# A change to a kernel

A Trainium2 kernel in raw Bass. Each change is traced through the code before it is run; then its result is given, and at the end why.

## The inputs

From the reference program:

~~~python
kernel_name = 'mk_cond_seq_d4_seqx_r8_96ba7b'
~~~

The reference program's inputs, by name, type and shape:

~~~text
x: float32 [16, 128, 128]
itok_B_0_7: int32 [16]
itok_B_6_14: int32 [16]
condB_theta: float32 [16]
condB_phi: float32 [16]
itok_B_0_15: int32 [16]
L0_cond_Wi: float32 [8, 128, 512]
L0_cond_bi: float32 [8, 512]
L0_cond_Wo: float32 [8, 512, 128]
L0_cond_bo: float32 [8, 128]
L0_cond_gamma: float32 [8, 128]
L0_cond_beta: float32 [8, 128]
L1_cond_ln_g: float32 [128]
L1_cond_ln_b: float32 [128]
L1_cond_subj_emb: float32 [32, 64]
L1_cond_hyp_w1: float32 [64, 128]
L1_cond_hyp_b1: float32 [128]
L1_cond_hyp_w2: float32 [128, 128]
L1_cond_hyp_b2: float32 [128]
L1_cond_sty_w1: float32 [128, 64]
L1_cond_sty_b1: float32 [64]
L1_cond_sty_w2: float32 [64, 256]
L1_cond_sty_b2: float32 [256]
L1_cond_router_w: float32 [128, 8]
L1_cond_exp_w1: float32 [8, 128, 512]
L1_cond_exp_b1: float32 [8, 512]
L1_cond_exp_w2: float32 [8, 512, 128]
L1_cond_exp_b2: float32 [8, 128]
L3_cond_down_W: float32 [32, 128]
L3_cond_down_b: float32 [32]
L3_cond_up_W: float32 [128, 32]
L3_cond_up_b: float32 [128]
L3_cond_expert_W: float32 [16, 32, 32]
L3_cond_expert_b: float32 [16, 32]
L3_cond_domain_emb: float32 [16, 32]
L3_cond_ln_gamma: float32 [128]
L3_cond_ln_beta: float32 [128]
~~~

## The kernel

This version passes the check below. Parts that the changes do not touch are left out, as marked.

~~~python
from contextlib import ExitStack
import concourse.bass as bass
from concourse import mybir
F32 = mybir.dt.float32
BF16 = mybir.dt.bfloat16
I32 = mybir.dt.int32
U32 = mybir.dt.uint32
ALU = mybir.AluOpType
ACT = mybir.ActivationFunctionType
AX = mybir.AxisListType
P = 128
ROUND = 12582912.0
TWO_PI_HI = 6.28125
TWO_PI_LO = 0.0019353071795864769
PI = 3.1415925
def small_layout(sizes):
    at, cols = {}, 0
    for name, width in sizes:
        at[name] = (cols, width)
        cols += width
    return at, cols
def conditional_layers_kernel(nc, x, ids3, l0_wi, l0_wo, l0_rows, small_in, exp_w1, exp_w2, exp_b2,
                              l3_w, l3_rows, out, small_sizes, subjects):
    NB, S, D = x.shape
    E0, _, FF = l0_wi.shape
    E1 = exp_w1.shape[0]
    at, small_cols = small_layout(small_sizes)
    NS = subjects
    SE, SH, SM = (at[name][1] for name in ("emb", "hyp_w1", "sty_w1"))
    E3, A, _ = l3_w.shape
    FC = FF // P
    GS = 4
    NG = NB // GS
    GW = GS * D
    TOPK = 2
    HALVES = 2
    HB = NB // HALVES
    HG = NG // HALVES
    KT = TOPK * HB
    BL = (TOPK * HB * S + E1 * (P - 1)) // P
    NBLK = HALVES * BL
    MT = E3 + 2
    W0_SLOTS = 6
    RING, YRING, TRING, WRING = 16, 4, 3, 6
    LEAD = 11
    WARM_START = (4, 3, 4)
    UNITS = [(GS * g, GS) for g in range(HG)] + [(b, 2) for b in range(GS * HG, NB, 2)]
    NU = len(UNITS)
    assert S == P and D == P and GW == 512 and FC * P == 512
    h_dram = [nc.dram_tensor(f"h_rows{h}", (HB * P, D), F32, kind="Internal").ap() for h in range(HALVES)]
    y_dram = [nc.dram_tensor(f"slot_rows{h}", (BL * P, D), F32, kind="Internal").ap() for h in range(HALVES)]
    with ExitStack() as ctx:
        def sb(name, shape, dt=F32):
            return ctx.enter_context(nc.sbuf_tensor(name, shape, dt))
        def sem(name):
            return ctx.enter_context(nc.semaphore(name))
        bank = [ctx.enter_context(nc.psum_tensor(f"bank{i}", [P, 512], F32)) for i in range(8)]
# ... lines 58 to 83 left out
        S_SIGN = col["sign"]
# ... lines 85 to 112 left out
        rw = part("router_w", P)
# ... lines 114 to 129 left out
        film = sb("film", [P, 2, 6, GS])
        hT = sb("hT", [P, 2, GW])
        h_row = sb("h_row", [P, 2, GS, D])
        top_v = sb("top_v", [P, NB, 8])
        top_i = sb("top_i", [P, GS, 8], U32)
        pick = [sb(f"pick{h}", [P, TOPK, E1, HB], BF16) for h in range(HALVES)]
        both = [sb(f"both{h}", [P, E1, HB], BF16) for h in range(HALVES)]
# ... lines 137 to 140 left out
        blk_start = sb("blk_start", [P, E1])
        slot_e = sb("slot_e", [P, TOPK, E1, HB])
        slot = sb("slot", [P, KT])
        slot_i = sb("slot_i", [P, HALVES, KT], I32)
        blk_of = sb("blk_of", [P, KT])
        blk_of_bf = sb("blk_of_bf", [P, KT], BF16)
        in_blk = sb("in_blk", [P, KT])
        hot_in = sb("hot_in", [P, KT, P], BF16)
        hot_blk = sb("hot_blk", [P, KT, 2, BL], BF16)
        hot_tmp = sb("hot_tmp", [P, KT, BL], BF16)
        src_p = sb("src_p", [P, BL])
        src_i = sb("src_i", [P, NBLK], I32)
        exp_cmp = sb("exp_cmp", [1, BL, E1])
        exp_f = sb("exp_f", [1, BL])
        exp_i = sb("exp_i", [1, NBLK], I32)
        soft = sb("soft", [P, NB, 8])
        soft_in = sb("soft_in", [P, NB, 8])
        soft_s = sb("soft_s", [P, 4, NB])
        gates = sb("gates", [P, TOPK, NB])
# ... lines 160 to 167 left out
        dwT_sw = part("down_T_swapped", P)
        uwT = part("up_T", A)
        b3 = part("l3_b", E3)
        e3 = part("l3_emb", E3)
        w3 = sb("w3", [A, E3, A])
        c3 = sb("c3", [A, MT])
        bias3 = sb("bias3", [MT, D])
# ... lines 175 to 198 left out
        earlier = lambda u: next(v for v in range(u - 1, -1, -1)
                                 if place(v) <= place(u) < place(v) + UNITS[v][1]) if UNITS[u][0] >= 2 * GS else None
# ... lines 201 to 211 left out
        l_w3 = sem("l_w3")
# ... lines 213 to 220 left out
        vc = sem("vc")
# ... lines 222 to 236 left out
        a_gelu = sem("a_gelu")
# ... lines 238 to 245 left out
        a_hT = sem("a_hT")
        p_warm = sem("p_warm")
        p_logit = sem("p_logit")
        p_rt = sem("p_rt")
        v_top = sem("v_top")
        a_hrow = sem("a_hrow")
# ... lines 252 to 262 left out
        p_m3 = sem("p_m3")
        a_m3 = sem("a_m3")
# ... lines 265 to 286 left out
            def __init__(self, eng, s):
                self.eng, self.s, self.n = eng, s, 0
            def do(self, ins):
                self.n += 1
                return ins.then_inc(self.s, 1)
            def settle(self):
                self.eng.wait_ge(self.s, self.n)
            def wait_for(self, count):
                self.eng.wait_ge(self.s, count)
        block = ctx.enter_context(nc.Block())
        row = lambda ap: ap.rearrange("(o n) -> o n", o=1)
        x_bank = bank[0]
        up_bank = lambda i: bank[1 + i % 2]
        down_bank = lambda g: bank[3 + g % 2]
        z_bank = lambda g: bank[5] if g % 2 == 0 else bank[0]
        logit_bank, row_bank, inv_bank = bank[6], bank[7], bank[5]
        RANK = HB * E1
        rank_in = logit_bank[:, P:P + RANK]
        rank_all = logit_bank[:, P + RANK:P + 2 * RANK]
        y_bank = lambda n: bank[3 + n % 2][:, 0:D]
        got_bank = lambda n: bank[3 + n % 2][:, P:2 * P]
        m3_bank = (bank[0], bank[1], bank[2], bank[7])
        pro = bank[7]
        q_se, q_h1, q_h2, q_s1, q_ga, q_be, q_bo = (pro[:, NB * i:NB * (i + 1)] for i in range(7))
        q_c3 = pro[0:A, 7 * NB:7 * NB + MT]
        q_bias3 = bank[5][0:MT, 0:D]
        uT_bank = (bank[5], bank[5], bank[5], bank[3], bank[5], bank[3])
        dn3_bank = (bank[6], bank[6], bank[6], bank[4], bank[6], bank[4])
        o3_bank = (bank[7], bank[0], bank[1], bank[2], bank[7], bank[0])
        used_by = lambda banks, u: [v for v in range(u) if banks[v] is banks[u]][-1:]
        @block.sync
        def _(sp):
            sp.dma_start(ids[:].rearrange("p k b -> p (k b)"), row(ids3).to_broadcast([NS, 3 * NB])).then_inc(l_ids, 16)
            sp.wait_ge(l_ids, 16)
            def load_rows0(g):
                for b in range(GS * g, GS * (g + 1)):
                    e = sp.value_load(ids[0:1, 0, b:b + 1], min_val=0, max_val=E0 - 1)
                    sp.dma_start(rows0[:, b].rearrange("p i d -> p (i d)"),
                                 l0_rows[bass.ds(e, 1), 1:3].rearrange("o i d -> o (i d)").to_broadcast([P, 2 * D]))\
                        .then_inc(l_rows0[g], 16)
            for b in range(NB):
# ... lines 328 to 339 left out
                if b == 9:
                    sp.dma_start(w3[:], l3_w.rearrange("e o a -> o e a")).then_inc(l_w3, 16)
                if b == 12:
                    load_rows0(2)
# ... lines 344 to 350 left out
            def load_w1(n):
                e = sp.value_load(exp_i[0:1, n:n + 1], min_val=0, max_val=E1 - 1)
                if n >= WRING:
                    sp.wait_ge(p_u, n - WRING + 1)
                sp.dma_start(w1_now[:, n % WRING, :], exp_w1[bass.ds(e, 1)].rearrange("o d f -> d (o f)"))\
                    .then_inc(l_w1[n % WRING], 16)
            def store_y(n):
                sp.wait_ge(v_y, n + 1)
                m = n % BL
                sp.dma_start(y_dram[n // BL][m * P:(m + 1) * P], y_blk[:, n % YRING, :]).then_inc(st_y[n % YRING], 16)
# ... lines 361 to 378 left out
        def _(pool):
            g_ = nc.gpsimd
            ch = Chain(pool, gc)
            g_.memset(ones_row[:], 1.0).then_inc(k_pool, 1)
            g_.memset(ident[:], 0.0).then_inc(k_pool, 1)
            g_.iota(col_i[:], [[1, P]], base=0, channel_multiplier=0).then_inc(k_pool, 1)
            g_.iota(part_i[:], [[0, 1]], base=0, channel_multiplier=1).then_inc(k_pool, 1)
            pool.wait_ge(k_pool, 4)
            g_.affine_select(out=ident[:], in_=ident[:], compare_op=ALU.not_equal, fill=1.0, base=0,
                             pattern=[[-1, P]], channel_multiplier=1).then_inc(k_pool, 1)
            g_.memset(minus_half[:], -0.5).then_inc(k_pool, 1)
            g_.memset(ones_bf[:], 1.0).then_inc(k_pool, 1)
            g_.memset(behind[:], -1.0).then_inc(k_pool, 1)
            g_.memset(scan_mask[:], 1.0).then_inc(k_pool, 1)
            g_.memset(a3[:], 1.0).then_inc(k_pool, 1)
            pool.wait_ge(k_pool, 10)
            g_.affine_select(out=behind[:], in_=behind[:], compare_op=ALU.is_ge, fill=0.0, base=0,
                             pattern=[[-1, P]], channel_multiplier=1).then_inc(k_pool, 1)
            g_.memset(scan_mask[:, :, 0:1], 0.0).then_inc(k_pool, 1)
            over_tokens = lambda v: v.rearrange("p (b o) -> p b o", o=1).to_broadcast([P, GS, P])
            def add_bo(g):
                pool.wait_ge(a_xT, g + 1)
                if g == 0:
                    pool.wait_ge(v_pro, 1)
                if g >= 2:
                    pool.wait_ge(p_sum, g - 1)
                g_.tensor_tensor(xbT[:, g % 2].rearrange("p (b s) -> p b s", b=GS),
                                 xT[:, g % 2].rearrange("p (b s) -> p b s", b=GS),
                                 over_tokens(bo_cols[:, GS * g:GS * (g + 1)]), ALU.add).then_inc(g_xbo, 1)
            def power(kind, g):
                pool.wait_ge(v_var[kind], g + 1)
                g_.tensor_tensor(rstd[:, kind, g % 2, :], veps[:, kind, g % 2, :], minus_half[:], ALU.pow)\
                    .then_inc(g_rstd[kind], 1)
            def hot_tiles(h):
                pool.wait_ge(v_tmp, h + 1)
                if h > 0:
                    pool.wait_ge(p_inv, h)
                g_.tensor_tensor(hot_blk[:, :, 1, :].rearrange("p (k t) n -> p k t n", k=TOPK),
                                 hot_tmp[:].rearrange("p (k t) n -> p k t n", k=TOPK),
                                 col_bf[:, 0:HB].rearrange("p (o t q) -> p o t q", o=1, q=1)
                                 .to_broadcast([P, TOPK, HB, BL]), ALU.mult).then_inc(g_hot, 1)
            def gather(n):
                if n >= RING:
                    pool.wait_ge(p_gT, n - RING + 1)
                g_.indirect_dma_start(got[:, n % RING, :], None, h_dram[n // BL],
                                      bass.IndirectOffsetOnAxis(ap=src_i[:, n:n + 1], axis=0))\
                    .then_inc(gat[n % RING], 16)
            def stored(h):
                pool.wait_ge(v_slot, h + 1)
                for i in range(YRING):
                    pool.wait_ge(st_y[i], 16 * len(range(i, (h + 1) * BL, YRING)))
            def fetch_row(u, t, k):
                h, j = t // HB, k * HB + t % HB
                g_.indirect_dma_start(y_in[:, t // GS, k, t % GS, :], None, y_dram[h],
                                      bass.IndirectOffsetOnAxis(ap=slot_i[:, h, j:j + 1], axis=0))\
                    .then_inc(l_y[u], 16)
            def rows_of(u):
                return [(u, t, k) for t in range(UNITS[u][0], UNITS[u][0] + UNITS[u][1]) for k in range(TOPK)]
            def fetch(u):
                for row_ in rows_of(u):
                    fetch_row(*row_)
            def power3(u):
                pool.wait_ge(v_var3, u + 1)
                g_.tensor_tensor(rs3[:, there(u)], ve3[:, there(u)], minus_half[:, 0:UNITS[u][1]], ALU.pow)\
                    .then_inc(g_rstd3, 1)
            add_bo(0)
            add_bo(1)
            power(0, 0)
            add_bo(2)
            power(1, 0)
            power(0, 1)
            add_bo(3)
            power(1, 1)
            power(2, 0)
            power(2, 1)
            power(0, 2)
            hot_tiles(0)
            pool.wait_ge(v_idx, 1)
            pool.wait_ge(st_h[0], 16)
            pool.wait_ge(st_h[1], 16)
            for n in range(BL):
                gather(n)
                if n == 1:
                    power(0, 3)
# ... lines 463 to 473 left out
            pool.wait_ge(st_h[2], 16)
            pool.wait_ge(st_h[3], 16)
            for n in range(BL, BL + LEAD):
                gather(n)
            stored(0)
            first_half = rows_of(0) + rows_of(1)
            for i in range(max(len(first_half), BL - LEAD)):
                if i < len(first_half):
                    fetch_row(*first_half[i])
                if BL + LEAD + i < NBLK:
                    gather(BL + LEAD + i)
                if i == 13:
                    power3(0)
            power3(1)
            stored(1)
            fetch(2)
            fetch(3)
            power3(2)
            fetch(4)
# ... lines 493 to 497 left out
        def _(act):
            a_ = nc.scalar
            def load_x(g):
                act.dma_start(x_sb[:, GS * g:GS * (g + 1), :],
                              x[GS * g:GS * (g + 1)].rearrange("b s d -> s b d")).then_inc(l_x[g], 16)
            def evac_xT(g):
                act.wait_ge(p_xT, g + 1)
                if g >= 2:
                    act.wait_ge(p_up, GS * (g - 1))
                    act.wait_ge(g_xbo, g - 1)
                a_.activation(xT[:, g % 2, :], x_bank[:], ACT.Copy).then_inc(a_xT, 1)
            def film_h(g, first=0, past=GS):
                if first == 0:
                    act.wait_ge(v_film, g + 1)
                    if g >= 2:
                        act.wait_ge(p_rt, g - 1)
                for k in range(first, past):
                    a_.activation(hT[:, g % 2, k * P:(k + 1) * P], z_bank(g)[:, k * P:(k + 1) * P],
                                  ACT.Identity, bias=film[:, g % 2, 1, k:k + 1],
                                  scale=film[:, g % 2, 0, k:k + 1]).then_inc(a_hT, 1)
            def store_rows(g):
                act.wait_ge(p_rt, g + 1)
                if g >= 2:
                    act.wait_ge(st_h[g - 2], 16)
                a_.activation(h_row[:, g % 2], row_bank[:], ACT.Copy).then_inc(a_hrow, 1)
                act.wait_ge(a_hrow, g + 1)
                act.dma_start(h_dram[g // HG].rearrange("(t p) d -> p t d", p=P)
                              [:, GS * (g % HG):GS * (g % HG + 1), :], h_row[:, g % 2])\
                    .then_inc(st_h[g], 16)
            def expert0(b):
                return act.value_load(ids[0:1, 0, b:b + 1], min_val=0, max_val=E0 - 1)
# ... lines 529 to 538 left out
            for b in range(NB):
# ... lines 540 to 542 left out
                for c in range(FC):
                    last = a_.activation(act0[:, b % 2, c, :], up_bank(b)[:, c * P:(c + 1) * P], ACT.Gelu,
                                         bias=cols[:, bass.ds(e * FC + (R_BI + c), 1)])
                last.then_inc(a_gelu, 1)
                if b + 1 < NB:
                    e = expert0(b + 1)
# ... lines 549 to 569 left out
                    store_rows(1)
            def hot_rows(h):
                act.wait_ge(v_tmp, h + 1)
                if h > 0:
                    act.wait_ge(p_inv, h)
                a_.activation(hot_blk[:, :, 0, :], hot_tmp[:], ACT.Identity, scale=part_f[:, 0:1]).then_inc(a_hot, 1)
            act.wait_ge(v_arg, 1)
            a_.activation(trig[:], arg[:], ACT.Sin).then_inc(a_trig, 1)
            hot_rows(0)
            for i in range(4):
                act.wait_ge(p_m3, i + 1)
                a_.activation(m3[0:A, GS * i:GS * (i + 1), :], m3_bank[i][0:A, :], ACT.Copy).then_inc(a_m3, 1)
            for i in range(E3, MT):
                last = a_.activation(m3[0:A, i, :], uwT, ACT.Copy)
            last.then_inc(a_m3, 1)
            def transposed(n):
                act.wait_ge(p_gT, n + 1)
                if n >= TRING:
                    act.wait_ge(p_u, n - TRING + 1)
                a_.activation(gotT[:, n % TRING, :], got_bank(n), ACT.Copy).then_inc(a_gT, 1)
            def block_expert(n):
                return act.value_load(exp_i[0:1, n:n + 1], min_val=0, max_val=E1 - 1)
            def hidden(n, e):
                act.wait_ge(p_u, n + 1)
                if n >= 2:
                    act.wait_ge(p_y, n - 1)
                for c in range(FC):
                    last = a_.activation(hid[:, n % 2, c, :], up_bank(n)[:, c * P:(c + 1) * P], ACT.Relu,
                                         bias=cols[:, bass.ds(e * FC + (R_B1 + c), 1)])
                last.then_inc(a_hid, 1)
            def evac_uT(u):
                act.wait_ge(p_uT, u + 1)
                if earlier(u) is not None:
                    act.wait_ge(p_res3, earlier(u) + 1)
                a_.activation(uT[:, wide(u)], uT_bank[u][:, 0:UNITS[u][1] * P], ACT.Copy).then_inc(a_uT, 1)
            def gelu3(u):
                act.wait_ge(p_dn3, u + 1)
                if earlier(u) is not None:
                    act.wait_ge(p_up3, earlier(u) + 1)
                a_.activation(a3[0:A, wide(u)], dn3_bank[u][0:A, 0:UNITS[u][1] * P], ACT.Gelu,
                              bias=cols[0:A, R_DB:R_DB + 1]).then_inc(a_gelu3, 1)
            def norm3(u):
                act.wait_ge(v_nmr3, u + 1)
                if earlier(u) is not None:
                    act.wait_ge(v_o3, earlier(u) + 1)
                for k in unit(u):
                    i = place(u) + k
                    last = a_.activation(z3[:, i, :], o3_bank[u][:, k * P:(k + 1) * P], ACT.Identity,
                                         bias=nmr3[:, i:i + 1], scale=rs3[:, i:i + 1])
                last.then_inc(a_z3, 1)
# ... lines 620 to 623 left out
            for k in range(NBLK):
# ... lines 625 to 637 left out
                if k == 10:
                    store_rows(3)
                if k == 13:
                    hot_rows(1)
                if k == 15:
                    act.wait_ge(v_smax, 1)
                    a_.activation(soft[:], soft_in[:], ACT.Exp).then_inc(a_sexp, 1)
                if k == 17:
                    a_.activation(warm[:], ones_row[:], ACT.Gelu).then_inc(ac, 1)
                if k == 37:
                    evac_uT(0)
                if k == 38:
                    gelu3(0)
                if k == 44:
                    evac_uT(1)
                if k == 45:
                    gelu3(1)
            norm3(0)
            norm3(1)
# ... lines 657 to 664 left out
        def _(pe):
            t_ = nc.tensor
            def mm(out_, lhsT, rhs, start=True, stop=True):
                return t_.matmul(out_, lhsT, rhs, start=start, stop=stop)
            def keep_warm(n, place, rhs):
                for _ in range(n):
                    mm(place[:, 0:rhs.shape[1]], ident[:], rhs).then_inc(p_warm, 1)
            def x_transposes(g):
                pe.wait_ge(l_x[g], 16)
                if g >= 1:
                    pe.wait_ge(a_xT, g)
                for k in range(GS):
                    last = t_.transpose(x_bank[:, k * P:(k + 1) * P], x_sb[:, GS * g + k, :], ident[:])
                last.then_inc(p_xT, 1)
            def hypernetwork(i):
                if i == 0:
# ... lines 681 to 683 left out
                    mm(q_bo, bo_rows[:], pick_l0[:])
                    mm(q_se[0:SE], emb_sb, pick_subj[:]).then_inc(p_pro, 1)
                else:
                    pe.wait_ge(v_pro, i)
                if i == 1:
                    mm(q_h1[0:SH], hw1, hyp_a[:]).then_inc(p_pro, 1)
                if i == 2:
                    mm(q_h2[0:SH], hw2, hyp_b[:]).then_inc(p_pro, 1)
                if i == 3:
                    mm(q_s1[0:SM], sw1, hyp_c[:]).then_inc(p_pro, 1)
                if i == 4:
                    mm(q_ga, sw2[:, 0:D], hyp_d[:])
                    mm(q_be, sw2[:, D:2 * D], hyp_d[:])
                    mm(q_c3, b3, ident[0:E3, 0:MT], stop=False)
                    mm(q_c3, e3, pick_tab[:], start=False).then_inc(p_pro, 1)
            def up(b):
                pe.wait_ge(a_xT, b // GS + 1)
                pe.wait_ge(l_wi[b % W0_SLOTS], 16 * (b // W0_SLOTS + 1))
                if b >= 2:
                    pe.wait_ge(a_gelu, b - 1)
                for c in range(FC):
                    last = mm(up_bank(b)[:, c * P:(c + 1) * P], wi[:, b % W0_SLOTS, c * P:(c + 1) * P],
                              xT[:, (b // GS) % 2, (b % GS) * P:(b % GS + 1) * P])
                last.then_inc(p_up, 1)
            def down(b):
                g, k = divmod(b, GS)
                ks = slice(k * P, (k + 1) * P)
                pe.wait_ge(a_gelu, b + 1)
                pe.wait_ge(l_wo[b % W0_SLOTS], 16 * (b // W0_SLOTS + 1))
                if k == 0 and g >= 2:
                    pe.wait_ge(v_l0, g - 1)
                for c in range(FC):
                    last = mm(down_bank(g)[:, ks], act0[:, b % 2, c, :], wo[:, b % W0_SLOTS, c, :],
                              start=(k == 0 and c == 0), stop=False)
                last.then_inc(p_down, 1)
                if k == 0:
                    pe.wait_ge(g_xbo, g + 1)
                last = mm(down_bank(g)[:, ks], xbT[:, g % 2, ks], ident[:], start=False, stop=(k == GS - 1))
                if k == GS - 1:
                    last.then_inc(p_sum, 1)
            def z_transposes(g):
                if g >= 2:
                    pe.wait_ge(a_hT, GS * (g - 1))
                if g == 1:
                    pe.wait_ge(a_xT, NG)
                for k in range(GS):
                    pe.wait_ge(v_z1, GS * g + k + 1)
                    last = t_.transpose(z_bank(g)[:, k * P:(k + 1) * P], z1[:, g % 2, k, :], ident[:])
                last.then_inc(p_zT, 1)
            def route(g):
                if g >= 1:
                    pe.wait_ge(a_hrow, g)
                    pe.wait_ge(v_top, g)
                else:
                    pe.wait_ge(v_pro, 5)
                for k in range(GS):
                    pe.wait_ge(a_hT, GS * g + k + 1)
                    last = mm(logit_bank[:, k * E1:(k + 1) * E1], hT[:, g % 2, k * P:(k + 1) * P], rw)
                last.then_inc(p_logit, 1)
                for k in range(GS):
                    last = t_.transpose(row_bank[:, k * P:(k + 1) * P], hT[:, g % 2, k * P:(k + 1) * P], ident[:])
                last.then_inc(p_rt, 1)
            def rank(h):
                pe.wait_ge(v_top, HG * (h + 1))
                flat = both[h][:].rearrange("p e t -> p (e t)")
                mm(rank_in, behind[:], flat)
                mm(rank_all, ones_bf[:], flat).then_inc(p_rank, 1)
            def inverse(h):
                pe.wait_ge(g_hot, h + 1)
                pe.wait_ge(a_hot, h + 1)
                for j in range(KT):
                    if j % 4 == 0:
                        pe.wait_ge(v_hot, 4 * h + j // 4 + 1)
                    last = mm(inv_bank[:, 0:2 * BL], hot_in[:, j, :],
                              hot_blk[:, j].rearrange("p a n -> p (a n)"), start=(j == 0), stop=(j == KT - 1))
                last.then_inc(p_inv, 1)
            pe.wait_ge(k_pool, 5)
            keep_warm(WARM_START[0], bank[6], ident[:])
            x_transposes(0)
            keep_warm(WARM_START[1], bank[6], ident[:])
            hypernetwork(0)
            keep_warm(WARM_START[2], bank[6], ident[:])
            for b in range(NB):
                g, k = divmod(b, GS)
                if k == 1 and g + 1 < NG:
                    x_transposes(g + 1)
                up(b)
# ... lines 771 to 782 left out
                if b == 14:
                    rank(0)
            down(NB - 1)
            pe.wait_ge(v_pro, 5)
            pe.wait_ge(l_rows3, 16)
            mm(q_bias3, c3[:], uwT, stop=False)
            mm(q_bias3, ones_row[:], ub, start=False).then_inc(p_bias, 1)
            pe.wait_ge(v_bias, 1)
            inverse(0)
            pe.wait_ge(l_w3, 16)
            for e in range(E3):
                if e == 0:
                    pe.wait_ge(a_hT, 2 * GS)
                if e == GS:
                    pe.wait_ge(a_gelu, NB)
                if e == 3 * GS:
                    pe.wait_ge(a_hrow, 2)
                last = mm(m3_bank[e // GS][0:A, (e % GS) * D:(e % GS + 1) * D], w3[:, e, :], uwT)
                if e % GS == GS - 1:
                    last.then_inc(p_m3, 1)
            pe.wait_ge(l_w2, 16 * (E1 + 1))
            def rows_T(n):
                pe.wait_ge(gat[n % RING], 16 * (n // RING + 1))
                if n >= 4:
                    pe.wait_ge(v_y, n - 3)
                t_.transpose(got_bank(n), got[:, n % RING, :], ident[:]).then_inc(p_gT, 1)
            def blk_up(n):
                pe.wait_ge(a_gT, n + 1)
                pe.wait_ge(l_w1[n % WRING], 16 * (n // WRING + 1))
                if n >= 2:
                    pe.wait_ge(a_hid, n - 1)
                for c in range(FC):
                    last = mm(up_bank(n)[:, c * P:(c + 1) * P], w1_now[:, n % WRING, c * P:(c + 1) * P],
                              gotT[:, n % TRING, :])
                last.then_inc(p_u, 1)
            def blk_down(n, e):
                pe.wait_ge(a_hid, n + 1)
                pe.wait_ge(a_gT, min(n + 3, NBLK))
                if n >= NBLK - 2:
                    pe.wait_ge(v_y, n - 1)
                for c in range(FC):
                    last = mm(y_bank(n), hid[:, n % 2, c, :],
                              w2[:, bass.ds(e, 1), c, :].rearrange("p o d -> p (o d)"),
                              start=(c == 0), stop=(c == FC - 1))
                last.then_inc(p_y, 1)
            def l3_T(u):
                for v in used_by(uT_bank, u):
                    pe.wait_ge(a_uT, v + 1)
                for k in unit(u):
                    pe.wait_ge(v_u3, UNITS[u][0] + k + 1)
                    last = t_.transpose(uT_bank[u][:, k * P:(k + 1) * P], u_b[:, place(u) + k, :], ident[:])
                last.then_inc(p_uT, 1)
            def l3_down(u):
                pe.wait_ge(a_uT, u + 1)
                for v in used_by(dn3_bank, u):
                    pe.wait_ge(a_gelu3, v + 1)
                for k in unit(u):
                    i = place(u) + k
                    last = mm(dn3_bank[u][0:A, k * P:(k + 1) * P], dw_rot[:, UNITS[u][0] + k, :],
                              uT[:, i * P:(i + 1) * P])
                last.then_inc(p_dn3, 1)
            def l3_residual(u):
                for v in used_by(o3_bank, u):
                    pe.wait_ge(a_z3, v + 1)
                for k in unit(u):
                    i = place(u) + k
                    last = mm(o3_bank[u][:, k * P:(k + 1) * P], uT[:, i * P:(i + 1) * P], rot[:, UNITS[u][0] + k, :],
                              start=(k == 0), stop=False)
                last.then_inc(p_res3, 1)
            def l3_up(u):
                b, n = UNITS[u]
                pe.wait_ge(a_gelu3, u + 1)
                for k in unit(u):
                    i = place(u) + k
                    e = pe.value_load(m_idx[0:1, b + k:b + k + 1], min_val=0, max_val=MT - 1)
                    last = mm(o3_bank[u][:, k * P:(k + 1) * P], a3[:, i * P:(i + 1) * P],
                              m3[:, bass.ds(e, 1), :].rearrange("p o d -> p (o d)"), start=False, stop=(k == n - 1))
                last.then_inc(p_up3, 1)
            pe.wait_ge(v_exp, 1)
            pe.wait_ge(a_m3, 5)
            pe.wait_ge(v_l0, NG)
            rows_T(0)
            rows_T(1)
            for k in range(NBLK + 1):
                if k == BL + 1:
                    pe.wait_ge(v_exp, 2)
                if k >= 1:
                    e = pe.value_load(exp_i[0:1, k - 1:k], min_val=0, max_val=E1 - 1)
                if k < NBLK:
# ... lines 872 to 879 left out
                    z_transposes(3)
                if k == 8:
                    route(2)
                if k == 9:
                    route(3)
                if k == 11:
                    rank(1)
                if k == 16:
                    inverse(1)
                if k == 37:
                    pe.wait_ge(l_m3, 16)
                    pe.wait_ge(v_rot, 1)
                    pe.wait_ge(v_midx, 1)
                    l3_T(0)
                if k == 38:
                    l3_down(0)
                    l3_residual(0)
                if k == 39:
                    l3_up(0)
                if k == 44:
# ... lines 900 to 911 left out
        def _(dve):
            v_ = nc.vector
            ch = Chain(dve, vc)
            do, settle = ch.do, ch.settle
            dve.wait_ge(k_pool, 5)
# ... lines 917 to 958 left out
            settle()
            v_.tensor_scalar(arg[:], arg[:], PI, -PI, ALU.min, ALU.max).then_inc(v_arg, 1)
            dve.wait_ge(p_pro, 2)
            v_.tensor_scalar(hyp_b[:], q_h1, cols[:, R_H1:R_H1 + 1], 0.0, ALU.add, ALU.max).then_inc(v_pro, 1)
            dve.wait_ge(p_pro, 3)
            v_.tensor_scalar(hyp_c[:], q_h2, cols[:, R_H2:R_H2 + 1], None, ALU.add).then_inc(v_pro, 1)
# ... lines 965 to 972 left out
            v_.scalar_tensor_tensor(out=g_abs[:], in0=g_pre[:], scalar=-1.0, in1=g_pre[:],
                                    op0=ALU.mult, op1=ALU.max).then_inc(v_soft_in, 1)
            do(v_.tensor_scalar(g_pos[:], g_pre[:], 0.0, 1e-8, ALU.max, ALU.add))
            v_.tensor_tensor(g_sq[:], cols[:, R_LG:R_LG + 1], cols[:, R_LG:R_LG + 1], ALU.mult).then_inc(v_pro, 1)
# ... lines 977 to 982 left out
            def film_gain():
                dve.wait_ge(a_soft, 1)
                do(v_.tensor_tensor(film_g[:], g_pos[:], g_ln[:], ALU.add))
                settle()
            def stats(kind, g, src):
                before = ch.n
                for k in range(GS):
                    do(v_.bn_stats(st[:, kind, g % 2, k, :], src(k)))
                for k in range(GS):
                    ch.wait_for(before + k + 1)
                    do(v_.bn_aggr(mv[:, kind, g % 2, k, :], st[:, kind, g % 2, k, :]))
                settle()
            def l0_stats(g):
                dve.wait_ge(p_sum, g + 1)
                stats(0, g, lambda k: down_bank(g)[:, k * P:(k + 1) * P])
                v_.tensor_scalar(veps[:, 0, g % 2, :], mv[:, 0, g % 2, :, 1], 1e-12, None, ALU.add)\
                    .then_inc(v_var[0], 1)
            def l0_centre_scale(g):
                dve.wait_ge(l_rows0[g], 16 * GS)
                for k in range(GS):
                    last = v_.scalar_tensor_tensor(
                        out=z0[:, g % 2, k, :], in0=down_bank(g)[:, k * P:(k + 1) * P],
                        scalar=mv[:, 0, g % 2, k, 0:1], in1=rows0[:, GS * g + k, 0, :],
                        op0=ALU.subtract, op1=ALU.mult)
                last.then_inc(v_l0, 1)
            def l0_spread_shift(g):
                dve.wait_ge(g_rstd[0], g + 1)
                dve.wait_ge(v_l0, g + 1)
                for k in range(GS):
                    do(v_.scalar_tensor_tensor(
                        out=x1[:, GS * g + k, :], in0=z0[:, g % 2, k, :], scalar=rstd[:, 0, g % 2, k:k + 1],
                        in1=rows0[:, GS * g + k, 1, :], op0=ALU.mult, op1=ALU.add))
                settle()
            def l1_stats(g):
                stats(1, g, lambda k: x1[:, GS * g + k, :])
                v_.tensor_scalar(veps[:, 1, g % 2, :], mv[:, 1, g % 2, :, 1], 1e-5, None, ALU.add)\
                    .then_inc(v_var[1], 1)
            def l1_norm(g):
                dve.wait_ge(g_rstd[1], g + 1)
                if g >= 2:
                    dve.wait_ge(p_zT, g - 1)
                for k in range(GS):
                    v_.tensor_scalar(z1[:, g % 2, k, :], x1[:, GS * g + k, :], mv[:, 1, g % 2, k, 0:1],
                                     rstd[:, 1, g % 2, k:k + 1], ALU.subtract, ALU.mult).then_inc(v_z1, 1)
            g_col, b_col = cols[:, R_LG:R_LG + 1], cols[:, R_LB:R_LB + 1]
            def row_stats(g):
                dve.wait_ge(p_zT, g + 1)
                stats(2, g, lambda k: z_bank(g)[:, k * P:(k + 1) * P])
                v_.tensor_scalar(veps[:, 2, g % 2, :], mv[:, 2, g % 2, :, 1], g_sq[:], 1e-8, ALU.mult, ALU.add)\
                    .then_inc(v_var[2], 1)
                if g >= 2:
                    dve.wait_ge(a_hT, GS * (g - 1))
                f = film[:, g % 2]
                do(v_.tensor_scalar(f[:, 2, :], mv[:, 2, g % 2, :, 0], g_col, b_col, ALU.mult, ALU.add))
                settle()
                do(v_.tensor_scalar(f[:, 3, :], f[:, 2, :], -1.0, b_col, ALU.mult, ALU.add))
            def film_factors(g):
                dve.wait_ge(g_rstd[2], g + 1)
                bs = slice(GS * g, GS * (g + 1))
                f = film[:, g % 2]
                do(v_.tensor_tensor(f[:, 4, :], rstd[:, 2, g % 2, :], film_g[:, bs], ALU.mult))
                settle()
                do(v_.tensor_scalar(f[:, 0, :], f[:, 4, :], g_col, None, ALU.mult))
                do(v_.tensor_tensor(f[:, 5, :], f[:, 4, :], f[:, 3, :], ALU.mult))
                settle()
                v_.tensor_tensor(f[:, 1, :], f[:, 5, :], film_b[:, bs], ALU.add).then_inc(v_film, 1)
            def top2(g):
                dve.wait_ge(p_logit, g + 1)
                h, ts = g // HG, slice(GS * (g % HG), GS * (g % HG + 1))
                before = ch.n
                for k in range(GS):
                    do(v_.max(top_v[:, GS * g + k, :], logit_bank[:, k * E1:(k + 1) * E1]))
                for k in range(GS):
                    ch.wait_for(before + k + 1)
                    do(v_.max_index(top_i[:, k, :], top_v[:, GS * g + k, :], logit_bank[:, k * E1:(k + 1) * E1]))
                settle()
                for c in range(TOPK):
                    do(v_.tensor_tensor(pick[h][:, c, :, ts],
                                        col_f[:, 0:E1].rearrange("p (e o) -> p e o", o=1).to_broadcast([P, E1, GS]),
                                        top_i[:, :, c].rearrange("p (o t) -> p o t", o=1).to_broadcast([P, E1, GS]),
                                        ALU.is_equal))
                settle()
                v_.tensor_tensor(both[h][:, :, ts], pick[h][:, 0, :, ts], pick[h][:, 1, :, ts], ALU.add)\
                    .then_inc(v_top, 1)
            flat = lambda t: t[:].rearrange("p e t -> p (e t)")
            def count_blocks(h):
                dve.wait_ge(p_rank, h + 1)
# ... lines 1070 to 1101 left out
            def hot_blocks(h):
                if h > 0:
                    dve.wait_ge(p_inv, h)
                    dve.wait_ge(g_hot, h)
                    dve.wait_ge(a_hot, h)
                v_.tensor_tensor(hot_tmp[:], col_bf[:, 0:BL].rearrange("p (o n) -> p o n", o=1)
                                 .to_broadcast([P, KT, BL]),
                                 blk_of_bf[:].rearrange("p (j o) -> p j o", o=1).to_broadcast([P, KT, BL]),
                                 ALU.is_equal).then_inc(v_tmp, 1)
            def hot_slots(first, past):
                for j in range(first, past):
                    last = v_.tensor_scalar(hot_in[:, j, :], col_bf[:], in_blk[:, j:j + 1], None, ALU.is_equal)
                    if j % 4 == 3:
                        last.then_inc(v_hot, 1)
            def block_experts(h):
                v_.tensor_copy(slot_i[:, h, :], slot[:]).then_inc(v_slot, 1)
                do(v_.tensor_tensor(exp_cmp[:], col_f[0:1, 0:BL].rearrange("p (n o) -> p n o", o=1)
                                    .to_broadcast([1, BL, E1]),
                                    blk_end[0:1, :].rearrange("p (o e) -> p o e", o=1).to_broadcast([1, BL, E1]),
                                    ALU.is_ge))
                settle()
                do(v_.tensor_reduce(exp_f[:], exp_cmp[:], AX.X, ALU.add))
                settle()
                v_.tensor_scalar(exp_i[:, h * BL:(h + 1) * BL], exp_f[:], float(E1 - 1), None, ALU.min)\
                    .then_inc(v_exp, 1)
            def sources(h):
                dve.wait_ge(p_inv, h + 1)
                do(v_.tensor_copy(src_p[:], inv_bank[:, 0:BL]))
                settle()
                v_.scalar_tensor_tensor(out=src_i[:, h * BL:(h + 1) * BL], in0=inv_bank[:, BL:2 * BL],
                                        scalar=float(P), in1=src_p[:], op0=ALU.mult, op1=ALU.add).then_inc(v_idx, 1)
# ... lines 1133 to 1148 left out
            def rotation_factors():
                dve.wait_ge(a_trig, 1)
                do(v_.tensor_scalar(rot_swap[:], trig[:, 0, :], small[:, S_SIGN:S_SIGN + 1], None, ALU.mult))
                do(v_.tensor_scalar(rot_half[:, 0, :], trig[:, 1, :], parity[:, 0:1], None, ALU.mult))
                do(v_.tensor_scalar(rot_half[:, 1, :], trig[:, 1, :], parity[:, 1:2], None, ALU.mult))
                settle()
                for i in range(2):
                    do(v_.scalar_tensor_tensor(out=rot_cs[:, i, :], in0=rot_swap[:], scalar=parity[:, 1 - i:2 - i],
                                               in1=rot_half[:, i, :], op0=ALU.mult, op1=ALU.add))
                settle()
            def rotations(first, past):
                n = past - first
                do(v_.tensor_tensor(
                    rot[:, first:past, :].rearrange("p b (q j) -> p b q j", j=2),
                    pair_mask[:].rearrange("p (o q r) -> p o q r", o=1, r=1).to_broadcast([P, n, P // 2, 2]),
                    rot_cs[:, :, first:past].rearrange("p j (b o) -> p b o j", o=1).to_broadcast([P, n, P // 2, 2]),
                    ALU.mult))
            def down_rotated(step):
                over_b = lambda t: t.rearrange("p (o a) -> p o a", o=1).to_broadcast([P, NB, A])
                over_a_ = lambda t: t.rearrange("p (b o) -> p b o", o=1).to_broadcast([P, NB, A])
                if step == 0:
                    do(v_.tensor_tensor(dw_rot[:], over_b(dwT), over_a_(trig[:, 1, :]), ALU.mult))
                if step == 1:
                    do(v_.tensor_tensor(dw_tmp[:], over_b(dwT_sw), over_a_(rot_swap[:]), ALU.mult))
                if step == 2:
                    settle()
                    v_.tensor_tensor(dw_rot[:], dw_rot[:], dw_tmp[:], ALU.add).then_inc(v_rot, 1)
            def add_b2(n, e):
                dve.wait_ge(p_y, n + 1)
                if n >= YRING:
                    dve.wait_ge(st_y[n % YRING], 16 * (n // YRING))
                v_.tensor_tensor(y_blk[:, n % YRING, :], y_bank(n),
                                 b2_tab[:, bass.ds(e, 1), :].rearrange("p o d -> p (o d)"), ALU.add)\
                    .then_inc(v_y, 1)
            def combine(u, ks):
# ... lines 1184 to 1192 left out
                for i, k in enumerate(ks):
                    ch.wait_for(before + i + 1)
                    t = UNITS[u][0] + k
                    v_.scalar_tensor_tensor(out=u_b[:, place(u) + k, :], in0=y_in[:, t // GS, 1, t % GS, :],
                                            scalar=gates[:, 1, t:t + 1], in1=u_a[:, place(u) + k, :],
                                            op0=ALU.mult, op1=ALU.add).then_inc(v_u3, 1)
            def stats3(u):
                dve.wait_ge(p_up3, u + 1)
                before = ch.n
                for k in unit(u):
                    do(v_.bn_stats(st3[:, place(u) + k, :], o3_bank[u][:, k * P:(k + 1) * P]))
                for k in unit(u):
                    ch.wait_for(before + k + 1)
                    do(v_.bn_aggr(mv3[:, place(u) + k, :], st3[:, place(u) + k, :]))
                settle()
                v_.tensor_scalar(ve3[:, there(u)], mv3[:, there(u), 1], 1e-5, None, ALU.add).then_inc(v_var3, 1)
            def shift_of_norm3(u):
                dve.wait_ge(g_rstd3, u + 1)
                v_.scalar_tensor_tensor(out=nmr3[:, there(u)], in0=mv3[:, there(u), 0], scalar=-1.0,
                                        in1=rs3[:, there(u)], op0=ALU.mult, op1=ALU.mult).then_inc(v_nmr3, 1)
            over_k = lambda v, u: v.rearrange("p (o d) -> p o d", o=1).to_broadcast([P, UNITS[u][1], D])
            def scale_shift3(u):
                dve.wait_ge(a_z3, u + 1)
                do(v_.tensor_tensor(zg3[:, there(u), :], z3[:, there(u), :], over_k(g3, u), ALU.mult))
                settle()
                if earlier(u) is not None:
                    dve.wait_ge(s_out[earlier(u)], 16)
                v_.tensor_tensor(o3[:, there(u), :], zg3[:, there(u), :], over_k(be3, u), ALU.add).then_inc(v_o3, 1)
# ... lines 1221 to 1256 left out
            def b2_of(n):
                return dve.value_load(exp_i[0:1, n:n + 1], min_val=0, max_val=E1 - 1)
# ... lines 1259 to 1325 left out
def kernel(**inputs):
# ... lines 1327 to 1332 left out
    def columns(v):
        v = v.reshape(-1, min(v.shape[-1], P))
        return _np.pad(v.T, ((0, P - v.shape[1]), (0, 0)))
    def down(m):
        return _np.pad(m, ((0, P - m.shape[0]), (0, 0)))
# ... lines 1338 to 1340 left out
    small = [
        ("angle", _np.tile(_np.stack([th, th, ph, ph]), (d // 4, 1))),
        ("sign", _np.tile(_np.array([[-1.0], [1.0]], _np.float32), (d // 2, 1))),
# ... lines 1344 to 1379 left out
    for name, v in laid_out:
        v = _np.ascontiguousarray(v)
        arrays[f"in_{name}"] = v
        args.append(nc.dram_tensor(f"in_{name}", v.shape, _mybir.dt.from_np(v.dtype), kind="ExternalInput").ap())
    args.append(nc.dram_tensor("out_dram", a["x"].shape, _mybir.dt.float32, kind="ExternalOutput").ap())
# ... lines 1385 to 1389 left out
~~~

## The check

Each version is built for the chip and then run in the instruction-level simulator with its race detector on. The run must end, and the outputs must be finite and agree with the reference within bounds. A version can fail by a data race, a semaphore race, a deadlock, NaN or inf, wrong values, a read of memory that it has not written, or a refusal by the build. The simulator fills memory that was never written with NaN and refuses most reads of bytes that still belong to an earlier tile.

## Change 1, to the kernel above

~~~diff
--- before.py
+++ after.py
@@ -147,6 +147,7 @@
         in_blk = sb("in_blk", [P, KT])
         hot_in = sb("hot_in", [P, KT, P], BF16)
         hot_blk = sb("hot_blk", [P, KT, 2, BL], BF16)
+        rest = sb("rest", [1, 512])
         hot_tmp = sb("hot_tmp", [P, KT, BL], BF16)
         src_p = sb("src_p", [P, BL])
         src_i = sb("src_i", [P, NBLK], I32)
@@ -300,12 +301,13 @@
         down_bank = lambda g: bank[3 + g % 2]
         z_bank = lambda g: bank[5] if g % 2 == 0 else bank[0]
         logit_bank, row_bank, inv_bank = bank[6], bank[7], bank[5]
+        logits = lambda g, k: (logit_bank, inv_bank)[g % 2][:, k * E1:(k + 1) * E1]
         RANK = HB * E1
         rank_in = logit_bank[:, P:P + RANK]
         rank_all = logit_bank[:, P + RANK:P + 2 * RANK]
         y_bank = lambda n: bank[3 + n % 2][:, 0:D]
         got_bank = lambda n: bank[3 + n % 2][:, P:2 * P]
-        m3_bank = (bank[0], bank[1], bank[2], bank[7])
+        m3_bank = (bank[0], bank[7], bank[0], bank[7])
         pro = bank[7]
         q_se, q_h1, q_h2, q_s1, q_ga, q_be, q_bo = (pro[:, NB * i:NB * (i + 1)] for i in range(7))
         q_c3 = pro[0:A, 7 * NB:7 * NB + MT]
@@ -423,6 +425,11 @@
                 g_.indirect_dma_start(got[:, n % RING, :], None, h_dram[n // BL],
                                       bass.IndirectOffsetOnAxis(ap=src_i[:, n:n + 1], axis=0))\
                     .then_inc(gat[n % RING], 16)
+                if n >= 2:
+                    pause()
+            def pause():
+                ch.do(g_.memset(rest[:], 0.0))
+                ch.settle()
             def stored(h):
                 pool.wait_ge(v_slot, h + 1)
                 for i in range(YRING):
@@ -447,9 +454,9 @@
             add_bo(2)
             power(1, 0)
             power(0, 1)
-            add_bo(3)
             power(1, 1)
             power(2, 0)
+            add_bo(3)
             power(2, 1)
             power(0, 2)
             hot_tiles(0)
@@ -480,6 +487,7 @@
             for i in range(max(len(first_half), BL - LEAD)):
                 if i < len(first_half):
                     fetch_row(*first_half[i])
+                    pause()
                 if BL + LEAD + i < NBLK:
                     gather(BL + LEAD + i)
                 if i == 13:
@@ -576,9 +584,11 @@
             act.wait_ge(v_arg, 1)
             a_.activation(trig[:], arg[:], ACT.Sin).then_inc(a_trig, 1)
             hot_rows(0)
-            for i in range(4):
+            def evac_m3(i):
                 act.wait_ge(p_m3, i + 1)
                 a_.activation(m3[0:A, GS * i:GS * (i + 1), :], m3_bank[i][0:A, :], ACT.Copy).then_inc(a_m3, 1)
+            evac_m3(0)
+            evac_m3(1)
             for i in range(E3, MT):
                 last = a_.activation(m3[0:A, i, :], uwT, ACT.Copy)
             last.then_inc(a_m3, 1)
@@ -644,6 +654,10 @@
                     a_.activation(soft[:], soft_in[:], ACT.Exp).then_inc(a_sexp, 1)
                 if k == 17:
                     a_.activation(warm[:], ones_row[:], ACT.Gelu).then_inc(ac, 1)
+                if k == 19:
+                    evac_m3(2)
+                if k == 20:
+                    evac_m3(3)
                 if k == 37:
                     evac_uT(0)
                 if k == 38:
@@ -731,15 +745,16 @@
                     last = t_.transpose(z_bank(g)[:, k * P:(k + 1) * P], z1[:, g % 2, k, :], ident[:])
                 last.then_inc(p_zT, 1)
             def route(g):
-                if g >= 1:
-                    pe.wait_ge(a_hrow, g)
-                    pe.wait_ge(v_top, g)
-                else:
+                if g >= 2:
+                    pe.wait_ge(v_top, g - 1)
+                if g == 0:
                     pe.wait_ge(v_pro, 5)
                 for k in range(GS):
                     pe.wait_ge(a_hT, GS * g + k + 1)
-                    last = mm(logit_bank[:, k * E1:(k + 1) * E1], hT[:, g % 2, k * P:(k + 1) * P], rw)
+                    last = mm(logits(g, k), hT[:, g % 2, k * P:(k + 1) * P], rw)
                 last.then_inc(p_logit, 1)
+                if g >= 1:
+                    pe.wait_ge(a_hrow, g)
                 for k in range(GS):
                     last = t_.transpose(row_bank[:, k * P:(k + 1) * P], hT[:, g % 2, k * P:(k + 1) * P], ident[:])
                 last.then_inc(p_rt, 1)
@@ -789,17 +804,21 @@
             mm(q_bias3, ones_row[:], ub, start=False).then_inc(p_bias, 1)
             pe.wait_ge(v_bias, 1)
             inverse(0)
-            pe.wait_ge(l_w3, 16)
-            for e in range(E3):
-                if e == 0:
+            def experts3(i):
+                if i == 0:
+                    pe.wait_ge(l_w3, 16)
                     pe.wait_ge(a_hT, 2 * GS)
-                if e == GS:
-                    pe.wait_ge(a_gelu, NB)
-                if e == 3 * GS:
+                if i == 1:
                     pe.wait_ge(a_hrow, 2)
-                last = mm(m3_bank[e // GS][0:A, (e % GS) * D:(e % GS + 1) * D], w3[:, e, :], uwT)
-                if e % GS == GS - 1:
-                    last.then_inc(p_m3, 1)
+                if i == 2:
+                    pe.wait_ge(a_hT, NG * GS)
+                if i == 3:
+                    pe.wait_ge(a_hrow, NG)
+                for e in range(GS * i, GS * (i + 1)):
+                    last = mm(m3_bank[i][0:A, (e % GS) * D:(e % GS + 1) * D], w3[:, e, :], uwT)
+                last.then_inc(p_m3, 1)
+            experts3(0)
+            experts3(1)
             pe.wait_ge(l_w2, 16 * (E1 + 1))
             def rows_T(n):
                 pe.wait_ge(gat[n % RING], 16 * (n // RING + 1))
@@ -859,7 +878,7 @@
                               m3[:, bass.ds(e, 1), :].rearrange("p o d -> p (o d)"), start=False, stop=(k == n - 1))
                 last.then_inc(p_up3, 1)
             pe.wait_ge(v_exp, 1)
-            pe.wait_ge(a_m3, 5)
+            pe.wait_ge(a_gelu, NB)
             pe.wait_ge(v_l0, NG)
             rows_T(0)
             rows_T(1)
@@ -886,7 +905,12 @@
                     rank(1)
                 if k == 16:
                     inverse(1)
+                if k == 19:
+                    experts3(2)
+                if k == 20:
+                    experts3(3)
                 if k == 37:
+                    pe.wait_ge(a_m3, 5)
                     pe.wait_ge(l_m3, 16)
                     pe.wait_ge(v_rot, 1)
                     pe.wait_ge(v_midx, 1)
@@ -1051,10 +1075,10 @@
                 h, ts = g // HG, slice(GS * (g % HG), GS * (g % HG + 1))
                 before = ch.n
                 for k in range(GS):
-                    do(v_.max(top_v[:, GS * g + k, :], logit_bank[:, k * E1:(k + 1) * E1]))
+                    do(v_.max(top_v[:, GS * g + k, :], logits(g, k)))
                 for k in range(GS):
                     ch.wait_for(before + k + 1)
-                    do(v_.max_index(top_i[:, k, :], top_v[:, GS * g + k, :], logit_bank[:, k * E1:(k + 1) * E1]))
+                    do(v_.max_index(top_i[:, k, :], top_v[:, GS * g + k, :], logits(g, k)))
                 settle()
                 for c in range(TOPK):
                     do(v_.tensor_tensor(pick[h][:, c, :, ts],
~~~

### Trace

1. The hunks in order.
 - `rest = sb("rest", [1, 512])`: new SBUF buffer, 2 KiB of each partition.
 - `logits(g, k)`: logits move to bank 6 for even `g` and bank 5 for odd `g`. `m3_bank` goes from banks (0, 1, 2, 7) to (0, 7, 0, 7).
 - `pause()`: a Pool memset of `rest` plus a wait on `gc`, after gathers with n >= 2 and after `fetch_row` in the mixed loop.
 - `add_bo(3)` moves behind `power(1, 1)` and `power(2, 0)`.
 - `evac_m3`: 0 and 1 stay in place, 2 and 3 move to ACT k = 19 and 20.
 - `route`: the `v_top` wait becomes g - 1, and the `a_hrow` wait moves behind the logits.
 - `experts3(i)`: 0 and 1 stay, 2 and 3 move to PE k = 19 and 20, with new waits.
 - Before the block loop, `a_m3 >= 5` becomes `a_gelu >= NB`. The `a_m3` wait moves to k = 37.
 - `top2` reads `logits(g, k)`.

2. Sizes. `pick_tab`, `GS * HG` and the `g` range give NB = 16, NG = 4, HG = 2. `m3_bank[e // GS]` over four banks gives E3 = 16. `v_.max` writes 8 values and `soft` is 8 wide, so E1 is taken as 8. A group's logits then fill columns 0:32. BL = (2048 + 8·127)//128 = 23 and NBLK = 46.

3. `rest` and `pause`. `memset` of a [1, 512] fp32 SBUF tile is legal on Pool. `ch = Chain(pool, gc)` exists before use, and `pause` is bound before `gather` is first called. Each memset is followed by `settle`, so two writes of `rest` are ordered, and nobody reads it. Pool waits only for its own increment, so no cycle arises. The growth is 2 KiB and the SBUF total cannot be formed from the printed lines.

4. `route(1)` into bank 5. Who used bank 5 before? `z_transposes(0)` wrote it, `row_stats(0)` on DVE read it, and `film_h(0)` on ACT read it. `route(1)` executes `pe.wait_ge(a_hT, GS * g + k + 1)` = 5 before its first matmul. Value 5 needs all four `film_h(0)` activations. `film_h(0)` waits `v_film`, which follows `g_rstd[2]` and so `v_var[2]`, issued after the settled stats reads. All earlier readers are done. `film_h(1)` at that time reads bank 0. No conflict.

5. Next writers of bank 5 after `top2(1)`. `rank(0)` at b = 14 waits `v_top >= HG` = 2, and `v_top` 2 comes after the settled `max_index` reads of group 1. `q_bias3` and `inverse(0)` follow on PE. Where is `z_transposes(2)`? Its line is left out. If it came before `q_bias3`, that matmul would overwrite bank 5 with no wait on `film_h(2)`, so it belongs after `inverse(0)`, behind the `v_top >= 2` wait. Closed.

6. `route(3)`, k = 9, bank 5: it waits `a_hT >= 13`, which covers `film_h(2)` (values 9 to 12) and, through `v_film`, `row_stats(2)`. Its logits are read by `top2(3)`. `rank(1)` at k = 11 waits `v_top >= 4` and `inverse(1)` writes bank 5 at k = 16, so the read is over. `sources(0)` read bank 5 earlier; `gather(0)` waits `v_idx >= 1` and `rows_T(0)` waits `gat[0]`, so PE is past it.

7. `route(2)`, bank 6: `v_top >= 1` covers `top2(0)`. The other contents are `rank_in` and `rank_all` of half 0, read in `count_blocks`, whose body is partly left out. A DVE read of bank 6 beside a PE write would be a collision. PE has already run `inverse(0)` and waited on `gat[0]`, which stems from `src_i`, whose inputs are the slots made after that count on in-order DVE. Ordered. Each logit matmul is a single-matmul group with `start=True`, so bits cleared across the bank lose no accumulation.

8. The moved `a_hrow` wait: it now stands directly before the transposes into `row_bank`, the only writes it protects. For g = 1, `a_hrow >= 1` means that `store_rows(0)` has read bank 7. `p_rt` still follows both uses of `hT`, so `film_h(g + 2)` overwrites it safely.

9. `experts3(0)` and `(1)`. Bank 0 was read by `film_h(1)`, covered by `a_hT >= 8`. Bank 7 was read by `store_rows(1)`, covered by `a_hrow >= 2`. Banks 1 and 2 are no longer touched, and `a_gelu >= NB` before the loop protects them for `blk_up(0)` and `(1)`.

10. With `a_m3 >= 5` gone, does anything stop `z_transposes(3)` overwriting bank 0, or `route(2)` overwriting bank 7, before `evac_m3(0)` and `(1)` have read them? ACT issues both evacuations before any `transposed(n)`. PE at k = 0 waits `a_gT >= 1` in `blk_up(0)`. The Trainium skill (PSUM page) states that ScalarE's queue is strict FIFO, and the increment is attached to the later activation itself, so both reads precede it. Both overwriting steps are in later program positions of the block loop. Closed by `pe.wait_ge(a_gT, n + 1)`.

11. `experts3(2)`, k = 19, bank 0: `a_hT >= 16` covers `film_h(3)`, and `evac_m3(0)` is done by step 10. `experts3(3)`, k = 20, bank 7: `a_hrow >= 4` covers `store_rows(3)`, issued on ACT at k = 10. ACT waits `p_m3 >= 3` and then 4.
 `a_m3` counts: 2 evacuations, 1 for the copies into slots E3 to MT, then 2 more, making 5. PE waits 5 at k = 37, before bank 7 is rewritten by `l3_residual(0)` at k = 38 and before `m3` is read at k = 39. Bank 0 next serves unit 1 after that.

12. Cycle between ACT at k = 19 and PE at k = 19? PE reaches `experts3(2)` after `blk_up(19)` (`a_gT` 20, `a_hid` 18) and `blk_down(18)` (`a_hid` 19, `a_gT` 21). Those are `hidden(18)` and `transposed(20)`. The ACT body for `hidden` and `transposed` is left out, but the printed evacuations stand at its end, so ACT k = 18 work is issued already. At k = 20, PE needs `hidden(19)` and `transposed(21)`, likewise ahead of `evac_m3(3)` if `transposed` leads by two, as `a_gT, min(n + 3, NBLK)` implies. No cycle shows.

13. `add_bo(3)` behind `power(2, 0)`. `down(12)`, issued in the b = 13 trip if down trails up by one, waits `g_xbo >= 4`. `power(2, 0)` needs `row_stats(0)`, so `p_zT >= 1`, so `z_transposes(0)` must precede `down(12)` on PE. Its trip number is in left-out lines. `power(1, 1)` needs only `p_sum >= 2`, from `down(7)`. `rank(0)` at b = 14 needs both routes done, with `z_transposes(0)` needing only group 0's sums (`down(3)`), so it sits comfortably earlier in any sensible placement. On DVE, `row_stats(0)` standing behind group 3's statistics would close a cycle; the old order already had `power(2, 0)` ahead of `power(0, 2)`, so Pool forced it before group 2's variance was used. `evac_xT(3)` needs `g_xbo >= 2`, from `add_bo(1)`. The value of `g_xbo` keeps its order 0, 1, 2, 3. `xbT` slot 1 is guarded by `p_sum >= 2`.

14. `top2` operands: DVE reads one PSUM input of 8 columns, with `top_v` in SBUF. Legal as before.

15. Forecast. No fault follows from the printed lines. The riskiest new access is the reuse of banks 0 and 7 without the `a_m3` wait, closed by `a_gT >= 1` behind in-order ACT evacuations. The remaining doubt is the unseen trip of `z_transposes(0)` against `add_bo(3)`, which would show as a deadlock, and the SBUF total. The version is expected to pass.

Verdict before the run: it passes the check (chance of passing: 85 in 100).

### Result

The version passed the check. It also gave the right result on a Trainium2 chip.

## Why change 1 passed

A near version failed with a data race:

~~~text
PsumBankConflict: PSUM bank conflict (core 0): DVE READ(bank6) and the earlier PE WRITE(bank6) both use PSUM bank 6, partitions 0-31, and nothing orders them: the earlier instruction is PE instruction #175 and engine DVE is only synchronized with PE instructions through #160.
Prior Instruction I-4939 :  PE Matmult wait:S[a_hT]>=6 out=[dt.float32@bank6_set+40:[[512, 128], [1, 8]]] in=[dt.float32@small_set+729:[[993, 128], [1, 8]], dt.float32@hT_set+640:[[1024, 128], [1, 128]]] start_tensor_calc=True stop_tensor_calc=True tile_size=(128, 128) tile_position=(0, 0) 
[cut]
~~~

From that version to this one:

~~~diff
--- before.py
+++ after.py
@@ -302,5 +302,5 @@
         z_bank = lambda g: bank[5] if g % 2 == 0 else bank[0]
         logit_bank, row_bank, inv_bank = bank[6], bank[7], bank[5]
-        logits = lambda g, k: logit_bank[:, (g % 2 * GS + k) * E1:(g % 2 * GS + k + 1) * E1]
+        logits = lambda g, k: (logit_bank, inv_bank)[g % 2][:, k * E1:(k + 1) * E1]
         RANK = HB * E1
         rank_in = logit_bank[:, P:P + RANK]
~~~

The easiest place to break is `route(1)`. The change drops the old waits on `v_top` and `a_hrow` ahead of its logits, so for g = 1 only `a_hT` holds them. PE may therefore write group 1's logits while DVE still reads group 0's in `top2(0)`.

What keeps this right is `(logit_bank, inv_bank)[g % 2]`: group 0 sits in bank 6 and group 1 in bank 5. Bank 5's earlier readers are done, because the first matmul waits `a_hT` >= 5, after all four of `film_h(0)`. When bank 6 returns in `route(2)`, `pe.wait_ge(v_top, g - 1)` asks for 1, after `top2(0)`. `route(3)` asks for 2, after `top2(1)`.

The near version put both groups in bank 6 at separate columns. Its message names I-4939, waiting `a_hT` >= 6 and writing `bank6_set+40`, 8 wide. That is g = 1, k = 1, since (4 + 1)·8 = 40. DVE was synchronised with PE only through #160, not #175. The DVE read is likely `top2(0)`; the cut message does not name it.

The deciding rule is on the Trainium skill's PSUM page and in the message: two engines on one bank and 32-partition quadrant collide, even at disjoint columns. The near version on a chip: not run.

The trace in hindsight. Steps 4, 6 and 7 decided it, clearing banks 5 and 6 for `route`. None of them directly tests the dropped wait, `route(1)` beside `top2(0)`; the bank split answers it only by implication, and step 15 called another access the riskiest.

Step 13 is false in "`power(1, 1)` needs only `p_sum >= 2`": it waits `v_var[1]` >= 2, and behind that stand `l_rows0[1]` >= 64 and `g_rstd[0]` >= 2. Its "needing only group 0's sums" is false likewise: `z_transposes(0)` waits `v_z1`, which also needs `l_rows0[0]`, `g_rstd[0]` and `g_rstd[1]`.

Steps 5, 12 and 13 rested partly on left-out lines, and step 2 inferred its sizes; the message's 8-wide output bears out E1 = 8. Step 2 also wrongly lists `pick_tab` as a source of NB: in `mm(q_c3, e3, pick_tab[:], start=False)` it fills `q_c3`, which has MT columns. The result settles the doubts over space and a deadlock at `add_bo(3)`.

To carry over. When a change drops a wait so that PE can write the next group's matmul output while DVE reads the last one's, check that the two lie in different PSUM banks, not merely different columns, and that each bank's next reuse waits for its own reader.
